# A change to a kernel

A Trainium2 kernel in raw Bass. Each change is traced through the code before it is run; then its result is given, and at the end why.

## The kernel

This version passes the check below.

~~~python
from contextlib import ExitStack
import numpy as np
import concourse.bass as bass
from concourse import mybir
F32 = mybir.dt.float32
F32R = mybir.dt.float32r
I32 = mybir.dt.int32
ALU = mybir.AluOpType
ACT = mybir.ActivationFunctionType
P = 128
FIELDS = 40
E = 32
PER = P // E
GROUPS = FIELDS // PER
NB = 256
TILES = NB // P
HALF = 2
QUADS = 4
UNITS = []
for _c in range(GROUPS):
    _n = PER * (_c + 1) - (1 if _c else 0)
    UNITS += [(_c, list(range(_s, min(_s + 4, _n)))) for _s in range(0, _n, 4)]
_c, _fields = UNITS.pop()
UNITS += [(_c, _fields[:2]), (_c, _fields[2:])]
NU = len(UNITS)
UNIT_END = [sum(1 for c, _ in UNITS if c <= g) for g in range(GROUPS)]
BATCHES = NU // 2
Z_SLOTS = E // PER
Z_BANKS = -(-BATCHES // Z_SLOTS)
T_SLOTS = 2
PROD_SLOTS = 4
ROW_SLOTS = 5
E_SLOTS = 5
UNIT_START = [0] + UNIT_END[:-1]
LEAD = 8
AHEAD = sum(1 for u in UNIT_START if u < LEAD)
APART = 3
H1_TILES = 4
H2_TILES = 2
assert AHEAD < E_SLOTS and GROUPS % E_SLOTS == 0
assert NU % PROD_SLOTS == 0 and NU % T_SLOTS == 0
assert GROUPS % 2 == 0 and GROUPS % ROW_SLOTS == 0 and Z_BANKS % 2 == 0
GROUP_TILES = [PER * (c + 1) - (1 if c else 0) for c in range(GROUPS)]
W_TILES = sum(GROUP_TILES)
DENSE_AT = 16
LAYER1_PARTS = [(half, m) for half in range(2) for m in range(H1_TILES)]
LAYER2_PARTS = [(m, j) for m in range(H2_TILES) for j in range(H1_TILES)]
TAIL = ([("red", BATCHES - 1)] + [("layer1", Z_BANKS - 1, p) for p in range(len(LAYER1_PARTS))]
        + [("layer2", 0, p) for p in range(len(LAYER2_PARTS))] + [("layer3", 0)])
TAIL_AT = [1] + [2, 3, 3, 4, 5, 5, 6, 7] + [9, 9, 10, 10, 11, 11, 12, 12] + [15]
PIECE_TILES = 13
PIECE_SLOTS = 4
PIECES = -(-W_TILES // PIECE_TILES)
PIECES_TO_TURN = PIECES // AHEAD
def tile_of(c, i):
    return sum(GROUP_TILES[:c]) + i
def steps_of(first, last):
    at = {}
    for g in range(AHEAD, GROUPS):
        at.setdefault(UNIT_START[g] - LEAD, []).append(("turn", g))
    if not last:
        for g in range(AHEAD):
            at.setdefault(NU - 3 - APART * (AHEAD - 1 - g), []).append(("turn", GROUPS + g))
    steps, waiting = [], []
    for n in range(NU):
        steps += at.get(n, [])
        steps.append(("gen", n))
        if n >= 3 and n % 2:
            b = (n - 3) // 2
            steps.append(("red", b))
            if b % Z_SLOTS == Z_SLOTS - 1:
                bank_at = n
                waiting += [("layer1", b // Z_SLOTS, p) for p in range(len(LAYER1_PARTS))]
        ending = n >= NU - len(LAYER1_PARTS) // 2 - 1
        if waiting and n > bank_at + 1 and (n % 2 == 0 or ending):
            take = 2 if ending or len(waiting) == len(LAYER1_PARTS) else 1
            steps += waiting[:take]
            del waiting[:take]
        if not first:
            steps += [step for step, unit in zip(TAIL, TAIL_AT) if unit == n]
    assert not waiting
    return steps
def steps_before():
    steps = []
    for g in range(AHEAD):
        steps += [("split", p) for p in range(PIECES_TO_TURN * g, PIECES_TO_TURN * (g + 1))]
        steps.append(("turn", g))
    return steps + [("split", p) for p in range(PIECES_TO_TURN * AHEAD, PIECES)]
def misc_reads(steps, until):
    each = {("turn",): 2, ("layer2", len(LAYER2_PARTS) - 1): H2_TILES, ("layer3",): 1}
    return sum(each.get((s[0],) + s[2:], 0) for s in steps[:steps.index(until)])
def last_user(n, slots):
    return n - slots + 1
def ends_bank(b):
    return b % Z_SLOTS == Z_SLOTS - 1 or b == BATCHES - 1
def red_parts(b):
    def quadrants(b):
        return [(2 * s + h, 2 * b + s, h * HALF * NB, min(HALF, len(UNITS[2 * b + s][1]) - HALF * h) * NB)
                for s in range(2) for h in range(2) if len(UNITS[2 * b + s][1]) > HALF * h]
    rest = range(b + 1, min(BATCHES, (b // Z_SLOTS + 1) * Z_SLOTS))
    later = {q for other in rest for q, _, _, _ in quadrants(other)}
    return [part + (part[0] not in later,) for part in quadrants(b)]
def tower_kernel(nc, ids, tables, w_lay, w1_lay, b1, w2, b2, w3, dense_t, ident_in, select_in, out):
    batch = ids.shape[0]
    chunks = batch // NB
    H1, H2 = w2.shape
    M1, M2 = H1 // P, H2 // P
    KB = 2 * Z_BANKS
    GATHER = 16 * PER * TILES
    STACK = 16 * QUADS
    MISC = 2 * GROUPS + M2 + 1
    assert M1 == H1_TILES and M2 == H2_TILES
    spread = nc.dram_tensor("spread", [GROUPS, P, 2, NB], F32, kind="Internal").ap()
    spread_v = spread.rearrange("s (a e) h b -> s e a h b", e=E)
    ids_v = ids.rearrange("(k t p) f -> k p t f", t=TILES, p=P)
    out_v = out.rearrange("(k b) o -> k o b", b=NB)
    dense_v = dense_t.rearrange("d (k b) -> k d b", b=NB)
    with ExitStack() as ctx:
        def sb(name, shape, dt=F32):
            return ctx.enter_context(nc.sbuf_tensor(name, shape, dt))
        def ps(name, shape):
            return ctx.enter_context(nc.psum_tensor(name, shape, F32))
        def sem(name):
            return ctx.enter_context(nc.semaphore(name))
        w_stack = sb("w_stack", [P, W_TILES * P], F32R)
        v_stack = sb("v_stack", [P, FIELDS - 1, NB], F32R)
        idx = sb("idx", [P, TILES, FIELDS], I32)
        rows = sb("rows", [P, ROW_SLOTS, TILES, P])
        e_t = sb("e_t", [P, E_SLOTS, NB])
        parts = sb("parts", [P, 2, 2, NB], F32R)
        w1_sb = sb("w1_sb", [P, KB, H1])
        w2_sb = sb("w2_sb", [P, M1, H2])
        w3_sb = sb("w3_sb", [P, M2])
        b1_sb = sb("b1_sb", [P, M1])
        b2_sb = sb("b2_sb", [P, M2])
        ident = sb("ident", [P, P])
        select = sb("select", [P, Z_SLOTS, E])
        late = sb("late", [P, PIECE_SLOTS * PIECE_TILES * P])
        z_at, h1_at = PROD_SLOTS * 4 * NB, (PROD_SLOTS * 4 + 4) * NB
        h2_at, late_end = h1_at + M1 * NB, h1_at + (M1 + M2) * NB
        assert late_end <= late.shape[1]
        prod = late[:, 0:z_at].rearrange("p (s n) -> p s n", s=PROD_SLOTS)
        z_sb = late[:, z_at:h1_at].rearrange("p (s b) -> p s b", s=2)
        h1_sb = late[:, h1_at:h2_at].rearrange("p (m b) -> p m b", m=M1)
        y_sb = h1_sb[0:1, 0, :]
        h2_sb = late[:, h2_at:late_end].rearrange("p (m b) -> p m b", m=M2)
        t_ps = ps("t_ps", [P, T_SLOTS, 4 * NB])
        z_ps = ps("z_ps", [P, HALF * NB])
        h1_ps = ps("h1_ps", [P, M1, NB])
        misc_ps = ps("misc_ps", [P, 2 * NB])
        w_loaded = [sem(f"w_loaded{b}") for b in range(PIECE_SLOTS)]
        w_rounded = sem("w_rounded")
        w_split = sem("w_split")
        selects_loaded = sem("selects_loaded")
        consts = sem("consts")
        idx_loaded = [sem(f"idx_loaded{c}") for c in range(GROUPS)]
        gathered = [sem(f"gathered{c}") for c in range(GROUPS)]
        group_begun = sem("group_begun")
        turned = sem("turned")
        misc_read = sem("misc_read")
        split_done = sem("split_done")
        spread_out = [sem(f"spread_out{b}") for b in range(2)]
        loads_begun = sem("loads_begun")
        stacked = [sem(f"stacked{c}") for c in range(GROUPS)]
        gen_done = sem("gen_done")
        mult_done = sem("mult_done")
        red_done = sem("red_done")
        z_read = sem("z_read")
        dense_loaded = sem("dense_loaded")
        layer1_done = sem("layer1_done")
        h1_ready = sem("h1_ready")
        layer2_done = sem("layer2_done")
        layer3_done = sem("layer3_done")
        stored = sem("stored")
        CONSTS = 16 * 5
        block = ctx.enter_context(nc.Block())
        def per_chunk(eng, body):
            body(0, steps_of(True, False))
            with eng.Fori(1, chunks - 1) as k:
                body(k, steps_of(False, False))
            body(chunks - 1, steps_of(False, True))
        def misc_start(k):
            return 2 * AHEAD if isinstance(k, int) and k == 0 else k * MISC + 2 * AHEAD - M2 - 1
        def piece_of(p):
            start, end = PIECE_TILES * p * P, min(PIECE_TILES * (p + 1), W_TILES) * P
            at = p % PIECE_SLOTS * PIECE_TILES * P
            return slice(start, end), slice(at, at + end - start)
        def after(eng, semaphore, count):
            if not (isinstance(count, int) and count <= 0):
                eng.wait_ge(semaphore, count)
        @block.sync
        def _(sp):
            for c in range(GROUPS):
                fs = slice(PER * c, PER * c + PER)
                sp.dma_start(idx[:, :, fs], ids_v[0, :, :, fs]).then_inc(idx_loaded[c], 16)
            def load_w(p):
                cols, raw = piece_of(p)
                if p >= PIECE_SLOTS:
                    sp.wait_ge(w_split, p - PIECE_SLOTS + 1)
                for q in range(QUADS):
                    sp.dma_start(late[E * q:E * q + E, raw], w_lay[:, cols]).then_inc(w_loaded[p % PIECE_SLOTS], 16)
            def store(k, g):
                sp.wait_ge(split_done, k * GROUPS + g + 1)
                sp.dma_start(spread[g % GROUPS], parts[:, g % 2, :, :].bitcast(F32)).then_inc(spread_out[g % 2], 16)
            def load(k, c):
                if c < AHEAD:
                    after(sp, gen_done, k * NU - (NU - UNIT_START[GROUPS - 1] - c - 1))
                    sp.sem_inc(loads_begun, 1)
                sp.wait_ge(spread_out[c % 2], (k * (GROUPS // 2) + c // 2 + 1) * 16)
                used = min(PER, FIELDS - 1 - PER * c)
                for q in range(QUADS):
                    sp.dma_start(v_stack[E * q:E * q + E, PER * c:PER * c + used, :].bitcast(F32),
                                 spread_v[c, :, 0:used, q % 2, :]).then_inc(stacked[c], 16)
            def load_idx(k, c):
                sp.wait_ge(gathered[c], (k + 1) * GATHER)
                fs = slice(PER * c, PER * c + PER)
                sp.dma_start(idx[:, :, fs], ids_v[k + 1, :, :, fs]).then_inc(idx_loaded[c], 16)
            def body(k, steps):
                last = ("turn", GROUPS) not in steps
                if not last:
                    for c in range(AHEAD):
                        load_idx(k, c)
                for step in steps:
                    if step[0] == "turn":
                        g = step[1]
                        store(k, g)
                        load(k + g // GROUPS, g % GROUPS)
                        if g < GROUPS and not last:
                            load_idx(k, g)
            parts_due = []
            for kind, n in steps_before():
                if kind == "split":
                    load_w(n)
                    if parts_due and n % PIECES_TO_TURN == PIECES_TO_TURN - 1:
                        store(0, parts_due[0])
                        load(0, parts_due.pop(0))
                else:
                    parts_due.append(n)
            for g in parts_due:
                store(0, g)
                load(0, g)
            per_chunk(sp, body)
        @block.gpsimd
        def _(pool):
            def body(k, first):
                for c in range(GROUPS):
                    pool.wait_ge(idx_loaded[c], (k + 1) * 16)
                    if not first or c >= ROW_SLOTS:
                        pool.wait_ge(turned, k * GROUPS + c + 1 - ROW_SLOTS)
                    pool.sem_inc(group_begun, 1)
                    for f in range(PER * c, PER * c + PER):
                        for t in range(TILES):
                            pool.indirect_dma_start(
                                out=rows[:, c % ROW_SLOTS, t, E * (f % PER):E * (f % PER) + E], out_offset=None,
                                in_=tables[f],
                                in_offset=bass.IndirectOffsetOnAxis(ap=idx[:, t, f:f + 1], axis=0),
                            ).then_inc(gathered[c], 16)
            body(0, True)
            with pool.Fori(1, chunks) as k:
                body(k, False)
        @block.scalar
        def _(act):
            act.dma_start(ident[:, :], ident_in).then_inc(selects_loaded, 16)
            act.dma_start(select[:, :, :], select_in).then_inc(selects_loaded, 16)
            act.dma_start(b1_sb[:, :], b1).then_inc(consts, 16)
            act.dma_start(b2_sb[:, :], b2).then_inc(consts, 16)
            act.dma_start(w3_sb[:, :], w3).then_inc(consts, 16)
            act.dma_start(w2_sb[:, :, :], w2.rearrange("(m p) n -> p m n", p=P)).then_inc(consts, 16)
            act.dma_start(w1_sb[:, :, :], w1_lay).then_inc(consts, 16)
            def split_w(p):
                cols, raw = piece_of(p)
                act.wait_ge(w_loaded[p % PIECE_SLOTS], (p // PIECE_SLOTS + 1) * 16 * QUADS)
                nc.scalar.copy(w_stack[:, cols], late[:, raw]).then_inc(w_rounded, 1)
            def turn(k, g):
                act.wait_ge(turned, k * GROUPS + g + 1)
                after(act, spread_out[g % 2], (k * (GROUPS // 2) + g // 2) * 16)
                before = g - E_SLOTS
                after(act, mult_done, k * NU + (UNIT_END[before] if before >= 0 else 0))
                nc.scalar.copy(parts[:, g % 2, 0, :], misc_ps[:, 0:NB]).then_inc(misc_read, 1)
                nc.scalar.copy(e_t[:, g % E_SLOTS, :], misc_ps[:, 0:NB]).then_inc(misc_read, 1)
            def read_z(k, zb):
                act.wait_ge(red_done, k * BATCHES + min((zb + 1) * Z_SLOTS, BATCHES))
                after(act, layer1_done, k * Z_BANKS + zb - 1)
                if isinstance(k, int) and k == 0 and zb == 0:
                    act.wait_ge(w_split, PIECES)
                nc.scalar.copy(z_sb[:, zb % 2, :], z_ps[:, :]).then_inc(z_read, 1)
                if zb == Z_BANKS - 1:
                    act.wait_ge(z_read, k * Z_BANKS + zb + 1)
                    act.dma_start(z_sb[DENSE_AT:DENSE_AT + dense_t.shape[0], zb % 2, NB:2 * NB],
                                  dense_v[k]).then_inc(dense_loaded, 16)
            def tail(k, step, reads):
                if step[0] == "red":
                    read_z(k, Z_BANKS - 1)
                elif step[0] == "layer1" and step[2] == len(LAYER1_PARTS) - 1:
                    act.wait_ge(layer1_done, (k + 1) * Z_BANKS)
                    after(act, stored, k * 16)
                    for m in range(M1):
                        nc.scalar.activation(h1_sb[:, m, :], h1_ps[:, m, :], ACT.Relu,
                                             bias=b1_sb[:, m:m + 1]).then_inc(h1_ready, 1)
                elif step[0] == "layer2" and step[2] == len(LAYER2_PARTS) - 1:
                    act.wait_ge(layer2_done, k + 1)
                    for m in range(M2):
                        nc.scalar.activation(h2_sb[:, m, :], misc_ps[:, m * NB:(m + 1) * NB], ACT.Relu,
                                             bias=b2_sb[:, m:m + 1]).then_inc(misc_read, 1)
                elif step[0] == "layer3":
                    act.wait_ge(layer3_done, k + 1)
                    nc.scalar.copy(y_sb[:, :], misc_ps[0:1, 0:NB]).then_inc(misc_read, 1)
                    act.wait_ge(misc_read, reads + 1)
                    act.dma_start(out_v[k], y_sb[:, :]).then_inc(stored, 16)
            def body(k, steps):
                for step in steps:
                    if step[0] == "turn":
                        turn(k, step[1])
                    elif step in TAIL:
                        tail(k - 1, step, misc_start(k) + misc_reads(steps, step))
                    elif step[0] == "red" and ends_bank(step[1]):
                        read_z(k, step[1] // Z_SLOTS)
            for step in steps_before():
                if step[0] == "split":
                    split_w(step[1])
                else:
                    turn(0, step[1])
            act.wait_ge(consts, CONSTS)
            per_chunk(act, body)
            for step in TAIL:
                tail(chunks - 1, step, misc_start(chunks) - 2 * AHEAD + misc_reads(TAIL, step))
            act.wait_ge(stored, chunks * 16)
        @block.vector
        def _(dve):
            def split_w(p):
                cols, raw = piece_of(p)
                dve.wait_ge(w_rounded, p + 1)
                nc.vector.tensor_tensor(w_stack[P // 2:P, cols], late[P // 2:P, raw],
                                        w_stack[P // 2:P, cols].bitcast(F32), ALU.subtract).then_inc(w_split, 1)
            def lower_part(k, g, reads):
                dve.wait_ge(misc_read, reads + 2)
                nc.vector.tensor_tensor(parts[:, g % 2, 1, :], e_t[:, g % E_SLOTS, :],
                                        parts[:, g % 2, 0, :].bitcast(F32), ALU.subtract).then_inc(split_done, 1)
            def body(k, steps):
                due = []
                for step in steps:
                    if step[0] == "turn":
                        due.append(step)
                    elif step[0] == "gen":
                        n = step[1]
                        c, fields = UNITS[n]
                        cols = len(fields) * NB
                        dve.wait_ge(gen_done, k * NU + n + 1)
                        after(dve, red_done, k * BATCHES + n // 2 - PROD_SLOTS // 2 + 1)
                        nc.vector.tensor_tensor(
                            prod[:, n % PROD_SLOTS, 0:cols].rearrange("p (i b) -> p i b", b=NB),
                            t_ps[:, n % T_SLOTS, 0:cols].rearrange("p (i b) -> p i b", b=NB),
                            e_t[:, c % E_SLOTS, :].unsqueeze(1).broadcast_to([P, len(fields), NB]),
                            ALU.mult).then_inc(mult_done, 1)
                        for turn in due:
                            lower_part(k, turn[1], misc_start(k) + misc_reads(steps, turn))
                        due.clear()
            for step in steps_before():
                if step[0] == "split":
                    split_w(step[1])
                else:
                    lower_part(0, step[1], 2 * step[1])
            per_chunk(dve, body)
        @block.tensor
        def _(pe):
            pe.wait_ge(selects_loaded, 2 * 16)
            def turn(k, g, reads):
                pe.wait_ge(gathered[g % GROUPS], (k + 1 + g // GROUPS) * GATHER)
                after(pe, misc_read, reads)
                for t in range(TILES):
                    mm = nc.tensor.transpose(misc_ps[:, t * P:(t + 1) * P], rows[:, g % ROW_SLOTS, t, :], ident[:, :])
                mm.then_inc(turned, 1)
            def gen(k, n):
                c, fields = UNITS[n]
                if n == UNIT_START[c]:
                    pe.wait_ge(stacked[c], (k + 1) * STACK)
                after(pe, mult_done, k * NU + last_user(n, T_SLOTS))
                for a, i in enumerate(fields):
                    at = tile_of(c, i) * P
                    mm = nc.tensor.matmul(t_ps[:, n % T_SLOTS, a * NB:(a + 1) * NB], w_stack[:, at:at + P],
                                          v_stack[:, i, :], start=True, stop=True)
                mm.then_inc(gen_done, 1)
            def red(k, b):
                if b % Z_SLOTS == 0:
                    after(pe, z_read, k * Z_BANKS + b // Z_SLOTS)
                pe.wait_ge(mult_done, k * NU + 2 * b + 2)
                for q, u, at, cols, closes in red_parts(b):
                    mm = nc.tensor.matmul(z_ps[E * q:E * q + E, 0:cols], select[:, b % Z_SLOTS, :],
                                          prod[:, u % PROD_SLOTS, at:at + cols],
                                          start=(b % Z_SLOTS == 0), stop=closes)
                mm.then_inc(red_done, 1)
            def layer1(k, zb, part):
                half, m = LAYER1_PARTS[part]
                if part == 0:
                    pe.wait_ge(z_read, k * Z_BANKS + zb + 1)
                kb = 2 * zb + half
                if kb == KB - 1 and m == 0:
                    pe.wait_ge(dense_loaded, (k + 1) * 16)
                mm = nc.tensor.matmul(h1_ps[:, m, :], w1_sb[:, kb, m * P:(m + 1) * P],
                                      z_sb[:, zb % 2, half * NB:(half + 1) * NB],
                                      start=(kb == 0 and m % 2 == 0), stop=(kb == KB - 1),
                                      skip_group_check=True)
                if part == len(LAYER1_PARTS) - 1:
                    mm.then_inc(layer1_done, 1)
            def tail(k, step, reads):
                if step[0] == "red":
                    red(k, step[1])
                elif step[0] == "layer1":
                    layer1(k, step[1], step[2])
                elif step[0] == "layer2":
                    m, j = LAYER2_PARTS[step[2]]
                    if step[2] == 0:
                        pe.wait_ge(misc_read, reads)
                        pe.wait_ge(h1_ready, (k + 1) * M1)
                    mm = nc.tensor.matmul(misc_ps[:, m * NB:(m + 1) * NB],
                                          w2_sb[:, j, m * P:(m + 1) * P], h1_sb[:, j, :],
                                          start=(j == 0), stop=(j == M1 - 1))
                    if step[2] == len(LAYER2_PARTS) - 1:
                        mm.then_inc(layer2_done, 1)
                else:
                    pe.wait_ge(misc_read, reads)
                    for j in range(M2):
                        mm = nc.tensor.matmul(misc_ps[0:1, 0:NB], w3_sb[:, j:j + 1], h2_sb[:, j, :],
                                              start=(j == 0), stop=(j == M2 - 1))
                    mm.then_inc(layer3_done, 1)
            def body(k, steps):
                for step in steps:
                    if step[0] == "turn":
                        turn(k, step[1], misc_start(k) + misc_reads(steps, step))
                    elif step[0] == "gen":
                        gen(k, step[1])
                    elif step in TAIL:
                        tail(k - 1, step, misc_start(k) + misc_reads(steps, step))
                    elif step[0] == "red":
                        red(k, step[1])
                    elif step[0] == "layer1":
                        layer1(k, step[1], step[2])
            for g in range(AHEAD):
                turn(0, g, 2 * g)
            pe.wait_ge(consts, CONSTS)
            pe.wait_ge(w_split, PIECES)
            per_chunk(pe, body)
            for step in TAIL:
                tail(chunks - 1, step, misc_start(chunks) - 2 * AHEAD + misc_reads(TAIL, step))
def kernel(**inputs):
    import concourse.bacc as bacc
    from concourse.bass_utils import run_bass_kernel_spmd
    nc = bacc.Bacc("TRN2", target_bir_lowering=False, num_devices=1)
    arrays = {}
    def give(name, a):
        a = np.ascontiguousarray(a)
        arrays[name] = a
        return nc.dram_tensor(name, a.shape, mybir.dt.from_np(a.dtype), kind="ExternalInput").ap()
    def pair(i, j):
        return i * FIELDS - i * (i + 1) // 2 + j - i - 1
    def columns(name):
        return np.asarray(inputs[name]).reshape(-1, P).T
    w = np.asarray(inputs["L0_rec_W"])
    w_lay = np.zeros((E, W_TILES, PER, E), w.dtype)
    w_top1 = np.asarray(inputs["W_top1"])
    w1_lay = np.zeros((P, 2 * Z_BANKS, w_top1.shape[1]), w_top1.dtype)
    for n, (c, fields) in enumerate(UNITS):
        for a, i in enumerate(fields):
            batch, q = n // 2, 2 * (n % 2) + a // HALF
            for jj in range(PER):
                j = PER * c + jj
                if j > i:
                    w_lay[:, tile_of(c, i), jj, :] = w[pair(i, j)]
                    row = E * q + PER * (batch % Z_SLOTS) + jj
                    w1_lay[row, 2 * (batch // Z_SLOTS) + a % HALF] = w_top1[pair(i, j)]
    pairs = w.shape[0]
    w1_lay[DENSE_AT:DENSE_AT + w_top1.shape[0] - pairs, -1] = w_top1[pairs:]
    select = np.zeros((P, Z_SLOTS, E), np.float32)
    for s in range(Z_SLOTS):
        for p in range(P):
            select[p, s, PER * s + p // E] = 1.0
    ids = give("ids", inputs["ids"])
    tables = [give(f"tbl_{f}", inputs[f"tbl_{f}"]) for f in range(FIELDS)]
    args = [
        give("w_lay", w_lay.reshape(E, -1)), give("w1_lay", w1_lay), give("b1_lay", columns("b_top1")),
        give("W_top2", inputs["W_top2"]), give("b2_lay", columns("b_top2")), give("w3_lay", columns("W_top3")),
        give("dense_t", np.asarray(inputs["dense_ctx"]).T), give("ident_lay", np.eye(P, dtype=np.float32)),
        give("select_lay", select),
    ]
    batch = inputs["ids"].shape[0]
    out = nc.dram_tensor("y", (batch, 1), F32, kind="ExternalOutput").ap()
    tower_kernel(nc, ids, tables, *args, out)
    r = run_bass_kernel_spmd(nc, [arrays], core_ids=[0])
    return r.results[0]["y"]
~~~

## The check

Each version is built for the chip and then run in the instruction-level simulator with its race detector on. The run must end, and the outputs must be finite and agree with the reference within bounds. A version can fail by a data race, a semaphore race, a deadlock, NaN or inf, wrong values, a read of memory that it has not written, or a refusal by the build. The simulator fills memory that was never written with NaN and refuses most reads of bytes that still belong to an earlier tile.

## Change 1, to the kernel above

~~~diff
--- before.py
+++ after.py
@@ -5,6 +5,8 @@
 F32 = mybir.dt.float32
 F32R = mybir.dt.float32r
 I32 = mybir.dt.int32
+BF16 = mybir.dt.bfloat16
+F16 = mybir.dt.float16
 ALU = mybir.AluOpType
 ACT = mybir.ActivationFunctionType
 P = 128
@@ -29,7 +31,9 @@
 Z_BANKS = -(-BATCHES // Z_SLOTS)
 T_SLOTS = 2
 PROD_SLOTS = 4
-ROW_SLOTS = 5
+HOT = 8
+GATHERED = [g for g in range(GROUPS) if g != HOT]
+ROW_SLOTS = 9
 E_SLOTS = 5
 UNIT_START = [0] + UNIT_END[:-1]
 LEAD = 8
@@ -39,16 +43,28 @@
 H2_TILES = 2
 assert AHEAD < E_SLOTS and GROUPS % E_SLOTS == 0
 assert NU % PROD_SLOTS == 0 and NU % T_SLOTS == 0
-assert GROUPS % 2 == 0 and GROUPS % ROW_SLOTS == 0 and Z_BANKS % 2 == 0
+assert GROUPS % 2 == 0 and len(GATHERED) * TILES % ROW_SLOTS == 0 and Z_BANKS % 2 == 0
 GROUP_TILES = [PER * (c + 1) - (1 if c else 0) for c in range(GROUPS)]
 W_TILES = sum(GROUP_TILES)
-DENSE_AT = 16
-LAYER1_PARTS = [(half, m) for half in range(2) for m in range(H1_TILES)]
+KB = 2 * Z_BANKS - 1
+LAST_BANK = BATCHES - (Z_BANKS - 1) * Z_SLOTS
+assert HALF * LAST_BANK == Z_SLOTS
+DENSE_AT = [E * q + E - 2 * PER for q in (1, 3)]
+DENSE_ROWS = 2 * PER
+assert [len(fields) for _, fields in UNITS[-2:]] == [2, 1]
+LAYER1_PARTS = [[(half, m) for half in range(2 if zb < Z_BANKS - 1 else 1) for m in range(H1_TILES)]
+                for zb in range(Z_BANKS)]
 LAYER2_PARTS = [(m, j) for m in range(H2_TILES) for j in range(H1_TILES)]
-TAIL = ([("red", BATCHES - 1)] + [("layer1", Z_BANKS - 1, p) for p in range(len(LAYER1_PARTS))]
+TAIL = ([("red", BATCHES - 1)] + [("layer1", Z_BANKS - 1, p) for p in range(len(LAYER1_PARTS[-1]))]
         + [("layer2", 0, p) for p in range(len(LAYER2_PARTS))] + [("layer3", 0)])
-TAIL_AT = [1] + [2, 3, 3, 4, 5, 5, 6, 7] + [9, 9, 10, 10, 11, 11, 12, 12] + [15]
-PIECE_TILES = 13
+TAIL_AT = [1] + [4, 5, 6, 7] + [9, 9, 10, 10, 11, 11, 12, 12] + [14]
+BLOCKS = 8
+LOOKUPS = [(block, t) for block in range(BLOCKS) for t in range(TILES)]
+HOT_SLOTS = 2
+TABLE_PARTS = 3
+IDS_AT = 16
+ONE_HOT_AT = UNIT_START[HOT] - LEAD - BLOCKS - 1
+PIECE_TILES = 12
 PIECE_SLOTS = 4
 PIECES = -(-W_TILES // PIECE_TILES)
 PIECES_TO_TURN = PIECES // AHEAD
@@ -57,7 +73,8 @@
 def steps_of(first, last):
     at = {}
     for g in range(AHEAD, GROUPS):
-        at.setdefault(UNIT_START[g] - LEAD, []).append(("turn", g))
+        unit = UNIT_START[g] - LEAD
+        at.setdefault(ONE_HOT_AT if g == HOT - 1 else unit, []).append(("turn", g))
     if not last:
         for g in range(AHEAD):
             at.setdefault(NU - 3 - APART * (AHEAD - 1 - g), []).append(("turn", GROUPS + g))
@@ -70,12 +87,18 @@
             steps.append(("red", b))
             if b % Z_SLOTS == Z_SLOTS - 1:
                 bank_at = n
-                waiting += [("layer1", b // Z_SLOTS, p) for p in range(len(LAYER1_PARTS))]
-        ending = n >= NU - len(LAYER1_PARTS) // 2 - 1
+                waiting += [("layer1", b // Z_SLOTS, p) for p in range(len(LAYER1_PARTS[0]))]
+        ending = n >= NU - len(LAYER1_PARTS[0]) // 2 - 1
         if waiting and n > bank_at + 1 and (n % 2 == 0 or ending):
-            take = 2 if ending or len(waiting) == len(LAYER1_PARTS) else 1
+            take = 2 if ending or len(waiting) == len(LAYER1_PARTS[0]) else 1
             steps += waiting[:take]
             del waiting[:take]
+        if n == IDS_AT:
+            steps.append(("hot_ids", 0))
+        for unit, kind in ((n, "one_hot"), (n - 1, "lookup")):
+            block = unit - ONE_HOT_AT
+            if 0 <= block < BLOCKS:
+                steps += [(kind, block * TILES + t) for t in range(TILES)]
         if not first:
             steps += [step for step, unit in zip(TAIL, TAIL_AT) if unit == n]
     assert not waiting
@@ -95,23 +118,34 @@
     return b % Z_SLOTS == Z_SLOTS - 1 or b == BATCHES - 1
 def red_parts(b):
     def quadrants(b):
-        return [(2 * s + h, 2 * b + s, h * HALF * NB, min(HALF, len(UNITS[2 * b + s][1]) - HALF * h) * NB)
-                for s in range(2) for h in range(2) if len(UNITS[2 * b + s][1]) > HALF * h]
+        cuts = [(0, HALF)] if b < BATCHES - LAST_BANK else [(h, 1) for h in range(HALF)]
+        slot = b % Z_SLOTS * len(cuts)
+        parts = []
+        for n, (tile, tiles) in enumerate(cuts):
+            for q in range(QUADS):
+                u, a = 2 * b + q // 2, q % 2 * HALF + tile
+                tiles_left = min(tiles, len(UNITS[u][1]) - a)
+                if tiles_left > 0:
+                    parts.append((q, slot + n, u, a * NB, tiles_left * NB, slot + n == 0))
+        return parts
     rest = range(b + 1, min(BATCHES, (b // Z_SLOTS + 1) * Z_SLOTS))
-    later = {q for other in rest for q, _, _, _ in quadrants(other)}
-    return [part + (part[0] not in later,) for part in quadrants(b)]
-def tower_kernel(nc, ids, tables, w_lay, w1_lay, b1, w2, b2, w3, dense_t, ident_in, select_in, out):
+    order = [part[0] for other in [b, *rest] for part in quadrants(other)]
+    return [part + (part[0] not in order[n + 1:],) for n, part in enumerate(quadrants(b))]
+def row_slot(g, t):
+    return (GATHERED.index(g) * TILES + t) % ROW_SLOTS
+def tower_kernel(nc, ids, tables, w_lay, w1_lay, b1, w2, b2, w3, dense_t, ident_in, select_in, hot_ids,
+                 hot_tables, row_numbers, out):
     batch = ids.shape[0]
     chunks = batch // NB
     H1, H2 = w2.shape
     M1, M2 = H1 // P, H2 // P
-    KB = 2 * Z_BANKS
     GATHER = 16 * PER * TILES
     STACK = 16 * QUADS
     MISC = 2 * GROUPS + M2 + 1
     assert M1 == H1_TILES and M2 == H2_TILES
     spread = nc.dram_tensor("spread", [GROUPS, P, 2, NB], F32, kind="Internal").ap()
     spread_v = spread.rearrange("s (a e) h b -> s e a h b", e=E)
+    hot_ids_16 = nc.dram_tensor("hot_ids_16", [batch // NB, PER * NB], F16, kind="Internal").ap()
     ids_v = ids.rearrange("(k t p) f -> k p t f", t=TILES, p=P)
     out_v = out.rearrange("(k b) o -> k o b", b=NB)
     dense_v = dense_t.rearrange("d (k b) -> k d b", b=NB)
@@ -125,7 +159,7 @@
         w_stack = sb("w_stack", [P, W_TILES * P], F32R)
         v_stack = sb("v_stack", [P, FIELDS - 1, NB], F32R)
         idx = sb("idx", [P, TILES, FIELDS], I32)
-        rows = sb("rows", [P, ROW_SLOTS, TILES, P])
+        rows = sb("rows", [P, ROW_SLOTS, P])
         e_t = sb("e_t", [P, E_SLOTS, NB])
         parts = sb("parts", [P, 2, 2, NB], F32R)
         w1_sb = sb("w1_sb", [P, KB, H1])
@@ -134,16 +168,28 @@
         b1_sb = sb("b1_sb", [P, M1])
         b2_sb = sb("b2_sb", [P, M2])
         ident = sb("ident", [P, P])
-        select = sb("select", [P, Z_SLOTS, E])
+        select = sb("select", [P, 2 * E - PER])
+        tables_16 = sb("tables_16", [P, BLOCKS, TABLE_PARTS, PER, E], BF16)
+        row_number = sb("row_number", [P, BLOCKS])
+        ids_raw = sb("ids_raw", [P, batch * PER // P], I32)
+        ids_half = sb("ids_half", [P, batch * PER // P], F16)
         late = sb("late", [P, PIECE_SLOTS * PIECE_TILES * P])
-        z_at, h1_at = PROD_SLOTS * 4 * NB, (PROD_SLOTS * 4 + 4) * NB
-        h2_at, late_end = h1_at + M1 * NB, h1_at + (M1 + M2) * NB
+        z_at = PROD_SLOTS * 4 * NB
+        h1_at = z_at + 2 * HALF * NB
+        late_end = h1_at + M1 * NB
         assert late_end <= late.shape[1]
         prod = late[:, 0:z_at].rearrange("p (s n) -> p s n", s=PROD_SLOTS)
         z_sb = late[:, z_at:h1_at].rearrange("p (s b) -> p s b", s=2)
-        h1_sb = late[:, h1_at:h2_at].rearrange("p (m b) -> p m b", m=M1)
+        h1_sb = late[:, h1_at:late_end].rearrange("p (m b) -> p m b", m=M1)
+        h2_sb = z_sb[:, 1, :].rearrange("p (m b) -> p m b", m=M2)
         y_sb = h1_sb[0:1, 0, :]
-        h2_sb = late[:, h2_at:late_end].rearrange("p (m b) -> p m b", m=M2)
+        ids_sb = late[:, h1_at:h1_at + PER * NB // 2].bitcast(F16).rearrange("p (f b) -> p f b", f=PER)
+        one_hot = late[:, h1_at + PER * NB // 2:late_end].bitcast(BF16).rearrange(
+            "p (s f b) -> p s f b", s=HOT_SLOTS, f=PER)
+        tables_raw = w1_sb[:, 0:2, :].rearrange("p k n -> p (k n)").rearrange("p (v f) -> p v f", v=BLOCKS)
+        tables_rest = w1_sb[:, 2:4, :].rearrange("p k n -> p (k n)").rearrange("p (v f) -> p v f", v=BLOCKS)
+        table_parts = tables_16.rearrange("p v s f e -> p s v (f e)")
+        assert PER * E * BLOCKS == 2 * H1 and HOT_SLOTS * PER * P * 2 == 4 * NB * 2
         t_ps = ps("t_ps", [P, T_SLOTS, 4 * NB])
         z_ps = ps("z_ps", [P, HALF * NB])
         h1_ps = ps("h1_ps", [P, M1, NB])
@@ -153,6 +199,14 @@
         w_split = sem("w_split")
         selects_loaded = sem("selects_loaded")
         consts = sem("consts")
+        hot_loaded = sem("hot_loaded")
+        table_copied = sem("table_copied")
+        table_subtracted = sem("table_subtracted")
+        ids_halved = sem("ids_halved")
+        ids_kept = sem("ids_kept")
+        hot_ids_loaded = sem("hot_ids_loaded")
+        one_hot_made = sem("one_hot_made")
+        looked_up = sem("looked_up")
         idx_loaded = [sem(f"idx_loaded{c}") for c in range(GROUPS)]
         gathered = [sem(f"gathered{c}") for c in range(GROUPS)]
         group_begun = sem("group_begun")
@@ -190,7 +244,7 @@
                 eng.wait_ge(semaphore, count)
         @block.sync
         def _(sp):
-            for c in range(GROUPS):
+            for c in GATHERED:
                 fs = slice(PER * c, PER * c + PER)
                 sp.dma_start(idx[:, :, fs], ids_v[0, :, :, fs]).then_inc(idx_loaded[c], 16)
             def load_w(p):
@@ -225,7 +279,7 @@
                         g = step[1]
                         store(k, g)
                         load(k + g // GROUPS, g % GROUPS)
-                        if g < GROUPS and not last:
+                        if g < GROUPS and g != HOT and not last:
                             load_idx(k, g)
             parts_due = []
             for kind, n in steps_before():
@@ -243,17 +297,21 @@
         @block.gpsimd
         def _(pool):
             def body(k, first):
-                for c in range(GROUPS):
+                waited = None
+                for n, c in enumerate(GATHERED):
                     pool.wait_ge(idx_loaded[c], (k + 1) * 16)
-                    if not first or c >= ROW_SLOTS:
-                        pool.wait_ge(turned, k * GROUPS + c + 1 - ROW_SLOTS)
-                    pool.sem_inc(group_begun, 1)
-                    for f in range(PER * c, PER * c + PER):
-                        for t in range(TILES):
+                    for t in range(TILES):
+                        back = n * TILES + t - ROW_SLOTS
+                        held = GATHERED[back // TILES] - (GROUPS if back < 0 else 0)
+                        if held != waited and not (first and back < 0):
+                            pool.wait_ge(turned, k * GROUPS + held + 1)
+                            waited = held
+                        pool.sem_inc(group_begun, 1)
+                        for f in range(PER):
                             pool.indirect_dma_start(
-                                out=rows[:, c % ROW_SLOTS, t, E * (f % PER):E * (f % PER) + E], out_offset=None,
-                                in_=tables[f],
-                                in_offset=bass.IndirectOffsetOnAxis(ap=idx[:, t, f:f + 1], axis=0),
+                                out=rows[:, row_slot(c, t), E * f:E * f + E], out_offset=None,
+                                in_=tables[PER * c + f],
+                                in_offset=bass.IndirectOffsetOnAxis(ap=idx[:, t, PER * c + f:PER * c + f + 1], axis=0),
                             ).then_inc(gathered[c], 16)
             body(0, True)
             with pool.Fori(1, chunks) as k:
@@ -261,11 +319,23 @@
         @block.scalar
         def _(act):
             act.dma_start(ident[:, :], ident_in).then_inc(selects_loaded, 16)
-            act.dma_start(select[:, :, :], select_in).then_inc(selects_loaded, 16)
+            act.dma_start(select[:, :], select_in).then_inc(selects_loaded, 16)
             act.dma_start(b1_sb[:, :], b1).then_inc(consts, 16)
             act.dma_start(b2_sb[:, :], b2).then_inc(consts, 16)
             act.dma_start(w3_sb[:, :], w3).then_inc(consts, 16)
             act.dma_start(w2_sb[:, :, :], w2.rearrange("(m p) n -> p m n", p=P)).then_inc(consts, 16)
+            act.dma_start(tables_raw, hot_tables).then_inc(hot_loaded, 16)
+            act.dma_start(ids_raw[:, :], hot_ids).then_inc(hot_loaded, 16)
+            act.dma_start(row_number[:, :], row_numbers).then_inc(hot_loaded, 16)
+            act.wait_ge(hot_loaded, 3 * 16)
+            nc.scalar.copy(table_parts[:, 0], tables_raw).then_inc(table_copied, 1)
+            nc.scalar.copy(ids_half[:, :], ids_raw[:, :]).then_inc(ids_halved, 1)
+            act.wait_ge(ids_halved, 1)
+            act.dma_start(hot_ids_16.rearrange("k n -> (k n)").rearrange("(p n) -> p n", p=P),
+                          ids_half[:, :]).then_inc(ids_kept, 16)
+            act.wait_ge(table_subtracted, 1)
+            nc.scalar.copy(table_parts[:, 1], tables_rest).then_inc(table_copied, 1)
+            act.wait_ge(table_subtracted, 2)
             act.dma_start(w1_sb[:, :, :], w1_lay).then_inc(consts, 16)
             def split_w(p):
                 cols, raw = piece_of(p)
@@ -283,17 +353,27 @@
                 after(act, layer1_done, k * Z_BANKS + zb - 1)
                 if isinstance(k, int) and k == 0 and zb == 0:
                     act.wait_ge(w_split, PIECES)
-                nc.scalar.copy(z_sb[:, zb % 2, :], z_ps[:, :]).then_inc(z_read, 1)
+                used = HALF * NB if zb < Z_BANKS - 1 else NB
+                nc.scalar.copy(z_sb[:, zb % 2, 0:used], z_ps[:, 0:used]).then_inc(z_read, 1)
                 if zb == Z_BANKS - 1:
                     act.wait_ge(z_read, k * Z_BANKS + zb + 1)
-                    act.dma_start(z_sb[DENSE_AT:DENSE_AT + dense_t.shape[0], zb % 2, NB:2 * NB],
-                                  dense_v[k]).then_inc(dense_loaded, 16)
+                    for n, at in enumerate(DENSE_AT):
+                        act.dma_start(z_sb[at:at + DENSE_ROWS, zb % 2, 0:NB],
+                                      dense_v[k, n * DENSE_ROWS:(n + 1) * DENSE_ROWS]).then_inc(dense_loaded, 16)
+            def load_hot_ids(k):
+                if isinstance(k, int) and k == 0:
+                    act.wait_ge(ids_kept, 16)
+                    act.wait_ge(w_split, PIECES)
+                else:
+                    act.wait_ge(stored, k * 16)
+                act.dma_start(ids_sb, hot_ids_16[k].unsqueeze(0).broadcast_to([P, PER * NB]).rearrange(
+                    "p (f b) -> p f b", f=PER)).then_inc(hot_ids_loaded, 16)
             def tail(k, step, reads):
                 if step[0] == "red":
                     read_z(k, Z_BANKS - 1)
-                elif step[0] == "layer1" and step[2] == len(LAYER1_PARTS) - 1:
+                elif step[0] == "layer1" and step[2] == len(LAYER1_PARTS[-1]) - 1:
                     act.wait_ge(layer1_done, (k + 1) * Z_BANKS)
-                    after(act, stored, k * 16)
+                    act.wait_ge(looked_up, (k + 1) * len(LOOKUPS))
                     for m in range(M1):
                         nc.scalar.activation(h1_sb[:, m, :], h1_ps[:, m, :], ACT.Relu,
                                              bias=b1_sb[:, m:m + 1]).then_inc(h1_ready, 1)
@@ -311,6 +391,8 @@
                 for step in steps:
                     if step[0] == "turn":
                         turn(k, step[1])
+                    elif step[0] == "hot_ids":
+                        load_hot_ids(k)
                     elif step in TAIL:
                         tail(k - 1, step, misc_start(k) + misc_reads(steps, step))
                     elif step[0] == "red" and ends_bank(step[1]):
@@ -336,11 +418,21 @@
                 dve.wait_ge(misc_read, reads + 2)
                 nc.vector.tensor_tensor(parts[:, g % 2, 1, :], e_t[:, g % E_SLOTS, :],
                                         parts[:, g % 2, 0, :].bitcast(F32), ALU.subtract).then_inc(split_done, 1)
+            def make_columns(k, n):
+                block, t = LOOKUPS[n]
+                if n == 0:
+                    dve.wait_ge(hot_ids_loaded, (k + 1) * 16)
+                after(dve, looked_up, k * len(LOOKUPS) + n - HOT_SLOTS + 1)
+                nc.vector.tensor_scalar(one_hot[:, n % HOT_SLOTS], ids_sb[:, :, t * P:(t + 1) * P],
+                                        row_number[:, block:block + 1], None,
+                                        op0=ALU.is_equal).then_inc(one_hot_made, 1)
             def body(k, steps):
                 due = []
                 for step in steps:
                     if step[0] == "turn":
                         due.append(step)
+                    elif step[0] == "one_hot":
+                        make_columns(k, step[1])
                     elif step[0] == "gen":
                         n = step[1]
                         c, fields = UNITS[n]
@@ -355,6 +447,12 @@
                         for turn in due:
                             lower_part(k, turn[1], misc_start(k) + misc_reads(steps, turn))
                         due.clear()
+            dve.wait_ge(table_copied, 1)
+            nc.vector.tensor_tensor(tables_rest, tables_raw, table_parts[:, 0],
+                                    ALU.subtract).then_inc(table_subtracted, 1)
+            dve.wait_ge(table_copied, 2)
+            nc.vector.tensor_tensor(table_parts[:, 2], tables_rest, table_parts[:, 1],
+                                    ALU.subtract).then_inc(table_subtracted, 1)
             for step in steps_before():
                 if step[0] == "split":
                     split_w(step[1])
@@ -368,8 +466,21 @@
                 pe.wait_ge(gathered[g % GROUPS], (k + 1 + g // GROUPS) * GATHER)
                 after(pe, misc_read, reads)
                 for t in range(TILES):
-                    mm = nc.tensor.transpose(misc_ps[:, t * P:(t + 1) * P], rows[:, g % ROW_SLOTS, t, :], ident[:, :])
+                    mm = nc.tensor.transpose(misc_ps[:, t * P:(t + 1) * P], rows[:, row_slot(g % GROUPS, t), :], ident[:, :])
                 mm.then_inc(turned, 1)
+            def look_up(k, n, reads):
+                block, t = LOOKUPS[n]
+                if n == 0:
+                    pe.wait_ge(misc_read, reads)
+                pe.wait_ge(one_hot_made, k * len(LOOKUPS) + n + 1)
+                for part in range(TABLE_PARTS):
+                    for f in range(PER):
+                        mm = nc.tensor.matmul(misc_ps[E * f:E * f + E, t * P:(t + 1) * P],
+                                              tables_16[:, block, part, f, :], one_hot[:, n % HOT_SLOTS, f, :],
+                                              start=(n == 0 and part == 0),
+                                              stop=(block == BLOCKS - 1 and part == TABLE_PARTS - 1),
+                                              skip_group_check=True)
+                mm.then_inc(looked_up, 1)
             def gen(k, n):
                 c, fields = UNITS[n]
                 if n == UNIT_START[c]:
@@ -384,23 +495,24 @@
                 if b % Z_SLOTS == 0:
                     after(pe, z_read, k * Z_BANKS + b // Z_SLOTS)
                 pe.wait_ge(mult_done, k * NU + 2 * b + 2)
-                for q, u, at, cols, closes in red_parts(b):
-                    mm = nc.tensor.matmul(z_ps[E * q:E * q + E, 0:cols], select[:, b % Z_SLOTS, :],
+                for q, s, u, at, cols, opens, closes in red_parts(b):
+                    mm = nc.tensor.matmul(z_ps[E * q:E * q + E, 0:cols],
+                                          select[:, E - PER - PER * s:2 * E - PER - PER * s],
                                           prod[:, u % PROD_SLOTS, at:at + cols],
-                                          start=(b % Z_SLOTS == 0), stop=closes)
+                                          start=opens, stop=closes)
                 mm.then_inc(red_done, 1)
             def layer1(k, zb, part):
-                half, m = LAYER1_PARTS[part]
+                half, m = LAYER1_PARTS[zb][part]
                 if part == 0:
                     pe.wait_ge(z_read, k * Z_BANKS + zb + 1)
                 kb = 2 * zb + half
                 if kb == KB - 1 and m == 0:
-                    pe.wait_ge(dense_loaded, (k + 1) * 16)
+                    pe.wait_ge(dense_loaded, (k + 1) * 16 * len(DENSE_AT))
                 mm = nc.tensor.matmul(h1_ps[:, m, :], w1_sb[:, kb, m * P:(m + 1) * P],
                                       z_sb[:, zb % 2, half * NB:(half + 1) * NB],
                                       start=(kb == 0 and m % 2 == 0), stop=(kb == KB - 1),
                                       skip_group_check=True)
-                if part == len(LAYER1_PARTS) - 1:
+                if part == len(LAYER1_PARTS[zb]) - 1:
                     mm.then_inc(layer1_done, 1)
             def tail(k, step, reads):
                 if step[0] == "red":
@@ -426,7 +538,10 @@
             def body(k, steps):
                 for step in steps:
                     if step[0] == "turn":
-                        turn(k, step[1], misc_start(k) + misc_reads(steps, step))
+                        if step[1] != HOT:
+                            turn(k, step[1], misc_start(k) + misc_reads(steps, step))
+                    elif step[0] == "lookup":
+                        look_up(k, step[1], misc_start(k) + misc_reads(steps, step))
                     elif step[0] == "gen":
                         gen(k, step[1])
                     elif step in TAIL:
@@ -455,32 +570,49 @@
         return i * FIELDS - i * (i + 1) // 2 + j - i - 1
     def columns(name):
         return np.asarray(inputs[name]).reshape(-1, P).T
+    table_rows = [inputs[f"tbl_{f}"].shape[0] for f in range(FIELDS)]
+    hot = sorted(sorted(range(FIELDS), key=lambda f: table_rows[f])[:PER])
+    order = [f for f in range(FIELDS) if f not in hot]
+    order[PER * HOT:PER * HOT] = hot
+    assert max(table_rows[f] for f in hot) <= BLOCKS * P
     w = np.asarray(inputs["L0_rec_W"])
     w_lay = np.zeros((E, W_TILES, PER, E), w.dtype)
     w_top1 = np.asarray(inputs["W_top1"])
-    w1_lay = np.zeros((P, 2 * Z_BANKS, w_top1.shape[1]), w_top1.dtype)
+    w1_lay = np.zeros((P, KB, w_top1.shape[1]), w_top1.dtype)
     for n, (c, fields) in enumerate(UNITS):
         for a, i in enumerate(fields):
-            batch, q = n // 2, 2 * (n % 2) + a // HALF
+            batch, q, half = n // 2, 2 * (n % 2) + a // HALF, a % HALF
+            zb, slot = batch // Z_SLOTS, batch % Z_SLOTS
+            if zb == Z_BANKS - 1:
+                slot, half = 2 * slot + half, 0
             for jj in range(PER):
                 j = PER * c + jj
                 if j > i:
-                    w_lay[:, tile_of(c, i), jj, :] = w[pair(i, j)]
-                    row = E * q + PER * (batch % Z_SLOTS) + jj
-                    w1_lay[row, 2 * (batch // Z_SLOTS) + a % HALF] = w_top1[pair(i, j)]
+                    first, second = sorted((order[i], order[j]))
+                    w_pair = w[pair(first, second)]
+                    w_lay[:, tile_of(c, i), jj, :] = w_pair if first == order[i] else w_pair.T
+                    w1_lay[E * q + PER * slot + jj, 2 * zb + half] = w_top1[pair(first, second)]
     pairs = w.shape[0]
-    w1_lay[DENSE_AT:DENSE_AT + w_top1.shape[0] - pairs, -1] = w_top1[pairs:]
-    select = np.zeros((P, Z_SLOTS, E), np.float32)
-    for s in range(Z_SLOTS):
-        for p in range(P):
-            select[p, s, PER * s + p // E] = 1.0
-    ids = give("ids", inputs["ids"])
-    tables = [give(f"tbl_{f}", inputs[f"tbl_{f}"]) for f in range(FIELDS)]
+    for n, at in enumerate(DENSE_AT):
+        w1_lay[at:at + DENSE_ROWS, -1] = w_top1[pairs + n * DENSE_ROWS:pairs + (n + 1) * DENSE_ROWS]
+    select = np.zeros((P, 2 * E - PER), np.float32)
+    select[np.arange(P), E - PER + np.arange(P) // E] = 1.0
+    ids_all = np.asarray(inputs["ids"])[:, order]
+    hot_tables = np.zeros((P, BLOCKS, PER, E), np.asarray(inputs["tbl_0"]).dtype)
+    for n, f in enumerate(hot):
+        table = np.zeros((BLOCKS * P, E), hot_tables.dtype)
+        table[:table_rows[f]] = np.asarray(inputs[f"tbl_{f}"])
+        hot_tables[:, :, n, :] = table.reshape(BLOCKS, P, E).transpose(1, 0, 2)
+    hot_ids = ids_all[:, PER * HOT:PER * HOT + PER].reshape(-1, NB, PER).transpose(0, 2, 1).reshape(P, -1)
+    row_numbers = (np.arange(BLOCKS)[None, :] * P + np.arange(P)[:, None]).astype(np.float32)
+    ids = give("ids", ids_all)
+    tables = [None if f in hot else give(f"tbl_{f}", inputs[f"tbl_{f}"]) for f in order]
     args = [
         give("w_lay", w_lay.reshape(E, -1)), give("w1_lay", w1_lay), give("b1_lay", columns("b_top1")),
         give("W_top2", inputs["W_top2"]), give("b2_lay", columns("b_top2")), give("w3_lay", columns("W_top3")),
         give("dense_t", np.asarray(inputs["dense_ctx"]).T), give("ident_lay", np.eye(P, dtype=np.float32)),
-        give("select_lay", select),
+        give("select_lay", select), give("hot_ids", hot_ids),
+        give("hot_tables", hot_tables.reshape(P, BLOCKS, PER * E)), give("row_numbers", row_numbers),
     ]
     batch = inputs["ids"].shape[0]
     out = nc.dram_tensor("y", (batch, 1), F32, kind="ExternalOutput").ap()
~~~

### Trace

1. Diff in order.
 - Constants: HOT=8, GATHERED, ROW_SLOTS 9, KB 7, per-bank LAYER1_PARTS, TAIL_AT, LOOKUPS, PIECE_TILES 12.
 - `steps_of`: group 7's turn moves; `hot_ids`, `one_hot` and `lookup` steps are added.
 - `red_parts`, `row_slot`: new cuts for the last z bank, per-tile row slots.
 - DRAM and SBUF: `hot_ids_16`, `rows`, `select`, `tables_16`, `row_number`, `ids_raw`, `ids_half`; views in `late` and `w1_sb`.
 - Semaphores: eight new ones, from `hot_loaded` to `looked_up`.
 - sync, gpsimd: group 8 is neither index-loaded nor gathered.
 - scalar: table splitting, id conversion, smaller `read_z`, two dense DMAs, `load_hot_ids`, a `looked_up` wait.
 - vector: two table subtractions, `make_columns`.
 - tensor: `look_up` into `misc_ps`, new `red` and `layer1` arguments, `turn` skipped for HOT.
 - host: reordered fields and new inputs.

2. Constants by hand. UNITS gives 1+2+...+10 = 55, plus one for the split: NU=56. UNIT_START is 0,1,3,6,10,15,21,28,36,45; AHEAD=4. BATCHES=28, Z_BANKS=4, LAST_BANK=4, and 2*4=8 meets its assert. The last unit holds fields 36 to 38, split [2,1]; that assert holds. `len(GATHERED) * TILES % ROW_SLOTS` is 18 % 9 = 0. ONE_HOT_AT = 36-8-8-1 = 19. Turns in chunk 0 then fall at n=2 (g 4), 7 (5), 13 (6), 19 (7), 28 (8), 37 (9), and at 44, 47, 50, 53 for the next chunk's 10 to 13.

3. Does SBUF still fit? Per partition: w_stack 211*512=108032, v_stack 39936, idx 320, rows 4608, e_t 5120, parts 4096, w1 7*2048=14336, w2 4096, small vectors 32, ident 512, select 240, tables_16 6144, row_number 32, late 4*12*512=24576. The sum is 212080. The usable figure is about 208 KiB after the descriptor scratch, as the Trainium skill states on its SBUF page. Left: about 750 bytes. `ids_raw` plus `ids_half` take batch/32*6 bytes: 384 at batch 2048, 768 at 4096. The batch is not printed; at 2048 it fits, even with some tens of bytes of padding.

4. Views. h1_at = 4096+1024 = 5120 and late_end = 6144, equal to late's 6144. `one_hot` covers 512 fp32 = 1024 bf16 = 2*4*128. `tables_raw` covers 2*512 = 8*128. The shape asserts pass.

5. Could the preamble race or lock on `w1_sb`? ACT waits `hot_loaded` 48, copies part 0, `table_copied`=1; DVE then subtracts into `tables_rest`, `table_subtracted`=1; ACT copies part 1, `table_copied`=2; DVE subtracts part 2, `table_subtracted`=2; only then does `act.dma_start(w1_sb[:, :, :], w1_lay)` run. Every reader of the staging bytes finishes before that load. `ids_half` is guarded by `ids_halved` before its DMA. This part proceeds.

6. Gather slots. For group 4, t=1 (n=4): back = 9-9 = 0, held = 0, the wait is `turned` >= 1. For group 9 (n=8), back 7 and 8 give held 3 and 4: `turned` >= 4, then 5. In chunk 0 those values come from turns 0 to 4, so the gathers of group 9 can run.

7. Hot ids and one-hot in chunk 0. At n=16 ACT waits `ids_kept` 16 and `w_split` PIECES, so the load over `late` follows the weight splitting. DVE's `make_columns(0,0)` waits `hot_ids_loaded` 16. `one_hot` slot n%2 is rewritten after `looked_up` >= n-1, which covers the matmul that used it. Each n has its own `one_hot_made` count. Both steps come before the matching lookup one unit later, so no cycle arises there.

8. Lookup sums. `look_up(0,0)` waits `misc_read` for all reads so far, including turn 7's two at n=19. With start only for n=0, part 0, each of four quadrants clears its own bank bits; t=1's first matmul finds clear bits and overwrites, later ones add, which agrees with the zero region on the Trainium skill's PSUM page. Lookups run at n=20 to 27, ahead of step ("turn", 8) at n=28.

9. Who tells ACT that `misc_ps` holds group 8? ACT's `turn` lies wholly between the two scalar hunks (old lines 272 to 282, eleven lines, shifted by a constant 71), so it is unchanged: `act.wait_ge(turned, k * GROUPS + g + 1)`. For k=0, g=8 that asks `turned` >= 9.

10. Who increments `turned`? Only `mm.then_inc(turned, 1)` at the end of PE's `turn`. PE's body now has `if step[1] != HOT:` before calling it, and `look_up` ends with `mm.then_inc(looked_up, 1)` alone. By n=28, PE has executed turns 0 to 7: `turned` = 8. The sixteen lookups leave it at 8.

11. Can a later increment supply the ninth? PE's next `turn` is g=9 at n=37. Before that PE meets gen 36, the first unit of group 8: `pe.wait_ge(stacked[c], (k + 1) * STACK)` with c=8, value 64. `stacked[8]` comes from SP's `load(0, 8)`, which waits `spread_out`, set by `store(0, 8)` after `split_done` >= 9. DVE's `lower_part(0, 8)` supplies that, after `misc_read` counts that include ACT's two copies of turn 8. ACT is held on `turned` >= 9. The chain closes on itself: ACT waits PE, PE waits SP, SP waits DVE, DVE waits ACT.

12. Even without gen 36, turn 9 waits `misc_read` counted by `misc_reads`, where ("turn", 8) adds 2 that ACT has not made. So no path raises `turned` past 8. ACT holds in its queue at n=28; later `read_z` calls are stuck behind it too.

13. Might something fail earlier? `red` for chunk 0's first banks opens each quadrant once at slot 0; `z_ps` reuse waits `z_read`. `select[:, E - PER - PER * s:2 * E - PER - PER * s]` for s=0 is 28:60 and for s=7 is 0:32, within 60 columns. The one-hot `tensor_scalar` takes a [P,1] fp32 scalar, legal on VectorE; ids up to 1023 are exact in fp16. The matmul pairs bf16 with bf16. The `h2_sb` overlay on z slot 1 and the two dense DMAs matter only after n=28, so they cannot be met first.

14. Weighing. The missing `turned` increment for group 8 is certain on every schedule, in chunk 0, before any output. A build refusal over space is the only rival and is not shown by the sum. The forecast is a hang with ACT at `turned` >= 9 and PE at gen 36.

Verdict before the run: it deadlocks (chance of passing: 3 in 100).

### Result

The version deadlocked.

~~~text
DeadlockException: Deadlock detected!
simulate(): machine quiescent with 41 timeline(s) still parked — deadlock:
  core 0 I-1148: parked on SemWait { wait: SyncWait { sync_type: semaphore, id: 137, ant_name: Some("turned"), wait_mode: sem_ge_imm, wait_value: Some(9), wait_reg: None }, receive_overhead_ns: 4 }
  core 0 I-1629: parked on SemWait { wait: SyncWait { sync_type: semaphore, id: 138, ant_name: Some("misc_read"), wait_mode: sem_ge_imm, wait_value: Some(18), wait_reg: None }, receive_overhead_ns: 7 }
  core 0 I-224: parked on SemWait { wait: SyncWait { sync_type: semaphore, id: 139, ant_name: Some("split_done"), wait_mode: sem_ge_imm, wait_value: Some(9), wait_reg: None }, receive_overhead_ns: 0 }
  core 0 I-2870: parked on SemWait { wait: SyncWait { sync_type: semaphore, id: 154, ant_name: Some("mult_done"), wait_mode: sem_ge_imm, wait_value: Some(30), wait_reg: None }, receive_overhead_ns: 29 }
[cut]
~~~

## Trying a fix

Steps 9 to 12 found it: I-1148 is ACT's turn 8 parked on `turned` at 9, and `split_done` at 9 waits behind it. PE must publish one `turned` increment for group 8, after all sixteen lookups, so that every later count still fits.

~~~diff
--- before.py
+++ after.py
@@ -539,5 +539,8 @@
                 for step in steps:
                     if step[0] == "turn":
-                        if step[1] != HOT:
+                        if step[1] == HOT:
+                            pe.wait_ge(looked_up, (k + 1) * len(LOOKUPS))
+                            pe.sem_inc(turned, 1)
+                        else:
                             turn(k, step[1], misc_start(k) + misc_reads(steps, step))
                     elif step[0] == "lookup":
~~~

The wait on `looked_up` makes the sixteen lookups complete before PE raises `turned` to 9, and PE issued them all by unit 27, so it cannot block. Each chunk again adds ten to `turned`, which suits ACT and Pool. Turn 9 follows ACT's reads through `misc_read`. The remaining risk is code past unit 28 that never ran: the last z bank, the dense rows, the `h2_sb` overlay, and the second chunk's id load. Chance of passing: 84 in 100.

The patched version passed the check.

The pass confirms that counting group 8 in `turned` closes the fault and that the code behind it runs through, though not on a chip. It cures the fault: ACT is released after the lookups. It gives up an overlap, since PE holds gen 28 until all sixteen finish. "PE must publish one `turned` increment" is false: ACT could wait on `looked_up` for group 8, with the waits on `turned` in ACT and Pool recounted at nine per chunk.

## Why change 1 failed

The rule is from the code: a wait's count must be one that increments not themselves held behind that wait can reach. Before the change PE turned all ten groups, so `k * GROUPS + g + 1` was always reached. The wait before `pe.sem_inc(turned, 1)` is needed too: the Trainium skill's PSUM page says that a sequencer instruction does not wait for earlier engine work to complete. A chip would likely hang on the failing version too, since no increment is left that can satisfy ACT's wait.

The trace in hindsight. Steps 9 and 10 decided it.

Step 14's "PE at gen 36" is false, and step 11's "Before that PE meets gen 36" holds only for the order of the code, since PE never gets there. DVE stops after unit 28 with `mult_done` 29, and gen 31 needs 30, so PE stops at gen 31. The link "PE waits SP" in step 11 falls with it: PE waits DVE directly, DVE waits ACT, ACT waits PE.

Step 9's "shifted by a constant 71" is false: the hunk headers give 353 - 283 = 70. Its conclusion that `turn` is unchanged holds.

Step 3's total of 212080 recounts correctly, and the run shows that the build accepted the space.

To carry over. When a change gives one group of a loop a different producer, list every wait on the old producer's semaphore and recount its target against the increments that remain, on every engine that counts by group number.
